# A change to a kernel

A Trainium2 kernel in raw Bass. Each change is traced through the code before it is run; then its result is given, and at the end why.

## The inputs

From the reference program:

~~~python
kernel_name = 'mk_early_fusion_embed_d1_tok_img256_r4_35f27a'
~~~

The reference program's inputs, by name, type and shape:

~~~text
x: float32 [8, 64, 64, 3]
x_txt: int32 [8, 512]
fside_BS_continuous_positions: float32 [8, 512]
L0_tok_fc0_w: float32 [3, 64]
L0_tok_fc0_b: float32 [64]
L0_tok_w1r: float32 [4, 64, 64, 16, 16]
L0_tok_w1i: float32 [4, 64, 64, 16, 16]
L0_tok_w2r: float32 [4, 64, 64, 16, 16]
L0_tok_w2i: float32 [4, 64, 64, 16, 16]
L0_tok_pw_w: float32 [4, 64, 64]
L0_tok_pw_b: float32 [4, 64]
L0_tok_gamma: float32 [4, 64]
L0_tok_beta: float32 [4, 64]
L0_tok_fc1_w: float32 [64, 128]
L0_tok_fc1_b: float32 [128]
L0_tok_fc2_w: float32 [128, 1]
L0_tok_fc2_b: float32 [1]
L0_txt_emb: float32 [64, 64]
L0_txt_locality_shapes: float32 [64, 4]
L0_txt_w1: float32 [128, 64, 7]
L0_txt_b1: float32 [128]
L0_txt_w2: float32 [64, 128, 5]
L0_txt_b2: float32 [64]
L0_txt_w3: float32 [1, 64, 3]
L0_txt_b3: float32 [1]
L0_txt_multiscale_widths: float32 [4]
L0_txt_scale_weights: float32 [4]
L0_attn_A_diag: float32 [64]
L0_attn_G_diag: float32 [64]
L0_attn_dt: float32 [64]
L0_attn_Bmat: float32 [64, 64, 2]
L0_attn_Cmat: float32 [64, 64, 2]
L0_attn_D: float32 [64]
L0_ffn_router_w1: float32 [64, 32]
L0_ffn_router_b1: float32 [32]
L0_ffn_router_w2: float32 [32, 6]
L0_ffn_router_b2: float32 [6]
L0_ffn_expert_w1: float32 [6, 64, 64]
L0_ffn_expert_b1: float32 [6, 64]
L0_ffn_expert_w2: float32 [6, 64, 64]
L0_ffn_expert_b2: float32 [6, 64]
L0_ffn_expert_w3: float32 [6, 64, 64]
L0_ffn_expert_b3: float32 [6, 64]
~~~

## The kernel

This version passes the check below. Parts that the changes do not touch are left out, as marked.

~~~python
from contextlib import ExitStack
import concourse.bass as bass
from concourse import mybir
import numpy as np
F32 = mybir.dt.float32
I32 = mybir.dt.int32
ALU = mybir.AluOpType
ACT = mybir.ActivationFunctionType
AX_X = mybir.AxisListType.X
P = 128
B, BP = 8, 4
X = Y = 64
C = D = 64
LAYERS = 4
KX, KY = 32, 16
PX = X * Y
NPAIR = X // 2
S = 512
ST = S // P
SCALES = 4
L = X + S
TILES = B * L // P
TT = B * ST
T = 16
CH = S // T
E, EP = 6, 3
EPS = 1e-5
TWO_PI_IN = 2 * np.pi * (1 - 2.0 ** -21)
NS = 8
NW = 8
WC = KX * C // 2
TILES_OF_CONSTANTS = {
    "main": [("ident", 128), ("dft_y", 64), ("dft_x", 128), ("idft_x", 256), ("idft_y", 256)],
    "text": [("cw1", 512), ("cb1", 1), ("cw2", 320), ("cb2", 1), ("cw3", 6), ("cb3", 1), ("emb", 68),
             ("vocab", 1), ("bytepos", ST), ("widths", SCALES), ("swts", SCALES), ("fc0", 128), ("fc0_b", 1),
             ("agd", 3)],
    "tail": [("fc1", 256), ("fc1_b", 1), ("fc2", 15), ("fc2_b", 1), ("eye2", 64), ("bmat", 256), ("cmat", 128), ("dvec", 64), ("rw1", 32), ("rb1", 1),
             ("rw2", 6), ("ew1", 384), ("eb1", 3), ("ew2", 384), ("eb2", 3), ("ew3", 384), ("eb3", 64)],
}
AT, WIDTH = {}, {}
for _tile, _cols in TILES_OF_CONSTANTS.items():
# ... lines 42 to 46 left out
UNITS = 16
AT_STEP = {}
# ... lines 49 to 56 left out
STEPS = KY + 2
FORWARD_X = [(2, 3), (4, 5), (6, 7), (8, 9), (10, 11), (12,), (13,), (14,), (15,)] + [()] * (STEPS - 9)
INVERSE_X = [()] * 9 + [(0, 1), (2, 3), (4, 5), (6, 7), (8, 9), (10, 11), (12, 13), (), (14, 15)]
READ_Z = [(), (0,), (1,), (2,), (3,)] + [()] * 5 + [(4, 5), (6, 7), (8, 9), (10, 11), (12, 13), (14,), (15,), ()]
ODD_POWERS = [(3, 1), (5, 3), (9, 4), (13, 3)]
GA = 8
def build_program(nc, xs, toks, pos, cmain, ctext, ctail, lconst, wspec, out):
    nc.disable_value_cache = True
    with ExitStack() as ctx:
        def sb(name, shape, dt=F32):
            return ctx.enter_context(nc.sbuf_tensor(name, shape, dt))
        def sem(name):
            return ctx.enter_context(nc.semaphore(name))
# ... lines 70 to 72 left out
        stage = sb("stage", [P, 6 * 512])
# ... lines 74 to 84 left out
        cst = sb("cst", [P, WIDTH["main"]])
# ... lines 86 to 88 left out
        banks = [ctx.enter_context(nc.psum_tensor(f"bank{i}", [P, 512], F32)) for i in range(8)]
        zdram = nc.dram_tensor("zdram", (KY, 8, 4, 16, 64), F32).ap()
# ... lines 91 to 95 left out
        NY = 2
        ys = [stage[:, 512 * (4 + i):512 * (5 + i)] for i in range(NY)]
        OB = (4, 5, 6, 0, 1, 2)
        NO = len(OB)
        ab1 = abuf[:, :, :].rearrange("p a n -> p (a n)")
        hb1 = hbuf[:, :, :].rearrange("p a n -> p (a n)")
        sp1 = big[:, :]
        csts = {"main": cst, "text": ab1[:, 4608:4608 + WIDTH["text"]], "tail": ab1[:, 5632:5632 + WIDTH["tail"]]}
        def c(name, rows=slice(0, P), lo=0, n=None):
            tile, a, b = AT[name]
            return csts[tile][rows, a + lo:(b if n is None else a + lo + n)]
        xt = [big[:, NW * WC + 512 * i:NW * WC + 512 * (i + 1)] for i in range(4)]
        XB = (0, 1, 4, 5)
# ... lines 109 to 130 left out
        ln_dve = sem("ln_dve"); ln_act = sem("ln_act"); tp_mm = sem("tp_mm"); tp_out = sem("tp_out")
        pw_mm = sem("pw_mm"); pw_out = sem("pw_out"); bu_mm = sem("bu_mm"); bu_out = sem("bu_out")
        st_mm = sem("st_mm"); st_out = sem("st_out"); ke_mm = sem("ke_mm"); ke_out = sem("ke_out")
# ... lines 134 to 136 left out
        tp2_mm = sem("tp2_mm"); tp2_out = sem("tp2_out")
        rh_mm = sem("rh_mm"); rh_act = sem("rh_act"); lg_mm = sem("lg_mm"); gate = sem("gate")
# ... lines 139 to 148 left out
        eb3, rb3 = (x[:, :, :].rearrange("p a n -> p (a n)").rearrange("p (t d) -> p t d", d=D) for x in (eb, rb))
        NH = 8
# ... lines 151 to 155 left out
        lnv = kb[:, 8 * D:8 * D + 8 * TILES].rearrange("p (k t) -> p k t", t=TILES)
        sx = sp1[:, 4096:4096 + 16 * S]
        sx4 = sx.rearrange("p (g c j) -> p g c j", c=CH, j=T)
        si = sp1[:, 0:16 * X].rearrange("p (g t) -> p g t", t=X)
        pm = amps[:, :, :].rearrange("p t d -> p (t d)").rearrange("p (k n) -> p k n", n=P)
        ph = ab1[:, 4608:4608 + 4 * P].rearrange("p (k n) -> p k n", n=P)
        qm = [x[:, P * i:P * (i + 1)] for x in (xd, posb) for i in range(4)]
        ends = stage[:, 1024:1536].rearrange("p (g c) -> p g c", c=CH)
        carry = stage[:, 1536:2048].rearrange("p (g c) -> p g c", c=CH)
        co = tv[:, 10, 8:22]
        def power(e):
            return pm[:, 2 ** e - 1, :] if e <= 4 else ph[:, e - 5, :]
        un = sp1[:, 4096:4096 + TILES * D].rearrange("p (t d) -> p t d", d=D)
        w1 = sp1[:, 6400:6400 + TILES * D].rearrange("p (t d) -> p t d", d=D)
        h2 = sp1[:, 1024:1024 + TILES * D].rearrange("p (t d) -> p t d", d=D)
        u2t = ab1[0:64, 0:B * L]
        gtt = ab1[64:70, 0:B * L]
        wr1 = sp1[:, 8704:11204]
        lg = wr1[:, 0:216].rearrange("p (t e) -> p t e", e=E)
        pr = wr1[:, 216:432].rearrange("p (t e) -> p t e", e=E)
        gv = wr1[:, 432:432 + 216 * 6].rearrange("p (k t e) -> p k t e", k=6, e=E)
        gs = wr1[:, 1728:1728 + 12 * TILES].rearrange("p (k t) -> p k t", t=TILES)
        gates = wr1[:, 2200:2200 + TILES * (E + 1)].rearrange("p (t e) -> p t e", e=E + 1)
        rh = [stage[0:33, 512 * i:512 * (i + 1)] for i in range(2)]
        NM = EP * TILES // 4
        ha = hb1[:, 0:512 * NM]
        hr = [hb1[:, 512 * (NM + i):512 * (NM + i + 1)] for i in range(4)]
# ... lines 183 to 185 left out
        def bc(v, n):
            return v.unsqueeze(2).to_broadcast([P, v.shape[1], n])
        def spectrum_parts(ky):
            src = banks[4 + ky % 2][:, :].rearrange("p (b k) -> p b k", b=BP)
            for part in range(2):
                for b2 in range(2):
                    yield (spec[64 * part:64 * part + 64, ky % NS, :, b2::2].rearrange("p k b -> p b k"),
                           src[64 * b2:64 * b2 + 64, :, 64 * part:64 * part + 64])
        def spectrum_room(eng, l, ky):
            eng.wait_ge(f2_mm, 16 * l + ky + 1)
            if ky >= NS:
                eng.wait_ge(mix_mm, 32 * l + NW + 2 * (ky - NS + 1))
        def rows_done(eng, l, g):
            eng.wait_ge(xt_dve, (GA + 16) * l + (2 * g + 2 if g < GA else GA + g + 1))
            if g >= GA:
                eng.wait_ge(xt_act, (16 - GA) * l + g - GA + 1)
        def y_done(eng, l, g):
            if g < GA:
                eng.wait_ge(af_dve, GA * l + g + 1)
            else:
                eng.wait_ge(af_act, (16 - GA) * l + g - GA + 1)
        def spectrum_done(eng, l, n):
            eng.wait_ge(s_dve, 8 * l + (n + 1) // 2)
            if n > 1:
                eng.wait_ge(s_act, 8 * l + n // 2)
        block = ctx.enter_context(nc.Block())
        @block.sync
        def _(sp):
            sp.dma_start(csts["text"], ctext).then_inc(text_in, 16)
            for b in range(B):
# ... lines 216 to 220 left out
                if b in (0, 1, 3, 5):
# ... lines 222 to 225 left out
                    sp.wait_ge(x_in, 16 * (bp + 1))
            sp.dma_start(cst[:, :], cmain).then_inc(const_in, 16)
            with sp.Fori(0, LAYERS) as l:
                def weights(n):
                    used = sp.snap(32 * l + n + 1)
                    if n == 0:
                        moved = sp.snap(l + 1)
                        sp.wait_ge(inverse_in, moved)
                    sp.wait_ge(mix_mm, used)
                    sp.wait_ge(const_in, 16)
                    sp.dma_start(wring[:, n % NW, :], wspec[bass.ds(2 * KY * l + n, 1)].rearrange("l p n -> (l p) n")
                                 ).then_inc(w_in[n % NW], 16)
                def positions(i):
                    sp.dma_start(posb[:, :], pos[bass.ds(2 * l + i, 1), :].to_broadcast([P, S])).then_inc(pos_in, 16)
# ... lines 240 to 249 left out
                def z_read(ky):
                    stored, used = sp.snap(64 * (4 * l + ky // 4 + 1)), sp.snap(16 * l + ky - 3)
                    sp.wait_ge(z_out[ky % 4], stored)
                    if ky >= 4:
                        sp.wait_ge(i1_mm, used)
                    sp.dma_start(z2[ky % 4], zdram[ky].rearrange("k q (r b) o -> (k q r) (b o)", r=2)
                                 ).then_inc(z_in[ky % 4], 16)
# ... lines 257 to 287 left out
        def _(pool):
# ... lines 289 to 297 left out
            G = nc.gpsimd.tensor_tensor
            with pool.Fori(0, LAYERS) as l:
                def unit_sum(m):
                    e, t = eb[:, m % 2, :], m // 2
                    pool.wait_ge(product, 16 * l + m + 1)
                    if m % 2 == 0:
                        pool.wait_ge(field_mm, 8 * l + t + 1)
                        G(basis[:, :], e[:, 0:S], e[:, S:2 * S], ALU.add).then_inc(e_free, 1)
                        nc.gpsimd.tensor_copy(ampr[:, t % 2, :], amps[:, bass.ds(8 * l + t, 1), :].rearrange("p a d -> p (a d)")
                                              ).then_inc(pstep, 1)
                    else:
                        G(e[:, 0:S], e[:, 0:S], e[:, S:2 * S], ALU.add).then_inc(pstep, 1)
                        pool.wait_ge(pstep, 16 * l + 2 * t + 2)
                        G(basis[:, :], basis[:, :], e[:, 0:S], ALU.add).then_inc(summed, 1)
# ... lines 312 to 325 left out
        def _(dve):
            links = [0]
            def link(ins):
                links[0] += 1
                ins.then_inc(vch, 1)
                dve.wait_ge(vch, links[0])
            V = nc.vector
# ... lines 333 to 393 left out
            CHAINED = 32
# ... lines 395 to 397 left out
                def chain(ins):
                    chained[0] += 1
                    ins.then_inc(dstep, 1)
                    dve.wait_ge(dstep, CHAINED * l + chained[0])
                def of_byte(v):
                    return v[:, bass.ds(8 * l + t, 1)]
# ... lines 404 to 430 left out
            with dve.Fori(0, LAYERS) as l:
# ... lines 432 to 444 left out
                def spectrum(ky):
                    spectrum_room(dve, l, ky)
                    for dst, src in spectrum_parts(ky):
                        ins = V.tensor_copy(dst, src)
                    ins.then_inc(s_dve, 1)
# ... lines 450 to 475 left out
                dve.wait_ge(bn_dve, 6 * l + 3)
                V.tensor_tensor(bn[:, 8:9], bn[:, 5:6], bn[:, 6:7], ALU.add).then_inc(bn_dve, 1)
                dve.wait_ge(bn_act, l + 1)
                V.reciprocal(bn[:, 10:11], bn[:, 9:10]).then_inc(bn_dve, 1)
# ... lines 480 to 490 left out
            V.tensor_scalar(pm[:, 0, 64:128], c("eye2"), o(11), None, ALU.mult)
            V.tensor_scalar(qm[0][:, 0:64], c("eye2"), o(12), None, ALU.mult)
            V.tensor_scalar(qm[0][:, 64:128], c("eye2"), o(13), None, ALU.mult).then_inc(pw_out, 1)
            for e in range(1, 9):
                dve.wait_ge(pw_mm, e)
                if e < 8:
                    V.tensor_copy(qm[e], banks[4][:, P:2 * P])
                V.tensor_copy(power(e), banks[4][:, 0:P]).then_inc(pw_out, 1)
            for i, (k, n) in enumerate(ODD_POWERS):
                dve.wait_ge(pw_mm, 9 + i)
                V.tensor_copy(pm[:, k - 1:k - 1 + n, :], banks[4 + i % 2][:, 0:P * n].rearrange("p (k n) -> p k n", n=P)
                              ).then_inc(pw_out, 1)
            im = c("cmat", lo=64, n=64)
            link(V.tensor_scalar(im, im, -1.0, None, ALU.mult))
            def layer_norm(src, dst, tmp, tiles, k):
                v = lambda i: lnv[:, i, tiles]
                link(V.reduce_sum(v(0), src, AX_X))
                link(V.tensor_scalar(v(1), v(0), 1.0 / D, None, ALU.mult))
                link(V.tensor_tensor(dst, src, bc(v(1), D), ALU.subtract))
                link(V.tensor_tensor(tmp, dst, dst, ALU.mult))
                link(V.reduce_sum(v(2), tmp, AX_X))
                V.tensor_scalar(v(3), v(2), 1.0 / D, EPS, ALU.mult, ALU.add).then_inc(ln_dve, 1)
                dve.wait_ge(ln_act, k)
                link(V.reciprocal(v(5), v(4)))
                V.tensor_tensor(dst, dst, bc(v(5), D), ALU.mult).then_inc(ln_dve, 1)
            dve.wait_ge(field_out, B)
            layer_norm(tok[:, 0:TT, :], un_t, w1_t, slice(0, TT), 1)
# ... lines 518 to 520 left out
            for m in range(16):
                dve.wait_ge(bu_mm, m + 1)
                V.tensor_scalar(sx[:, S * m:S * (m + 1)], banks[6 + m % 2][:, :], o(0), None, ALU.mult).then_inc(bu_out, 1)
            def image_tokens(half):
                dve.wait_ge(fc2_mm, 8 * (half + 1))
                for q in range(4):
                    r = slice(32 * q, 32 * q + 8)
                    ins = V.tensor_scalar(ft[half][r, :], banks[4 + half][r, :], c("fc2_b", r), None, ALU.add)
                ins.then_inc(ft_ready, 1)
            for j in range(1, T):
                dve.wait_ge(st_mm, j)
                V.tensor_tensor(sx4[:, :, :, j], banks[6][:, :].rearrange("p (g c) -> p g c", c=CH), sx4[:, :, :, j],
                                ALU.add).then_inc(st_out, 1)
                if j == 5:
                    image_tokens(0)
            dve.wait_ge(st_out, T - 1)
            V.tensor_copy(ends, sx4[:, :, :, T - 1]).then_inc(ke_out, 1)
            for i in range(5):
                d = 2 ** i
                dve.wait_ge(ke_mm, i + 1)
                V.tensor_tensor(ends[:, :, d:CH], banks[7][:, 0:16 * (CH - d)].rearrange("p (g c) -> p g c", g=16),
                                ends[:, :, d:CH], ALU.add).then_inc(ke_out, 1)
            image_tokens(1)
            dve.wait_ge(img_in, 16 * B)
            layer_norm(tok[:, TT:TILES, :], un_i, w1_i, slice(TT, TILES), 2)
            dve.wait_ge(tpi_mm, 1)
            V.tensor_copy(ut[:, B * S:B * L], banks[0][0:64, :]).then_inc(tpi_out, 1)
            dve.wait_ge(bi_out, 2)
            for i in range(6):
                d = 2 ** i
                for ri in range(2):
                    dve.wait_ge(ki_mm, 2 * i + ri + 1)
                    V.tensor_tensor(si[:, 8 * ri:8 * ri + 8, d:X],
                                    banks[2 * (i % 2) + ri][:, 0:8 * (X - d)].rearrange("p (g t) -> p g t", g=8),
                                    si[:, 8 * ri:8 * ri + 8, d:X], ALU.add).then_inc(ki_out, 1)
            dve.wait_ge(ki_out, 12)
            V.tensor_copy(carry[:, :, 0], si[:, :, X - 1]).then_inc(cy_out, 1)
# ... lines 558 to 562 left out
            dve.wait_ge(cy_out, 6)
            V.tensor_tensor(carry[:, :, 1:CH], carry[:, :, 1:CH], ends[:, :, 0:CH - 1], ALU.add).then_inc(cy_out, 1)
            for j in range(T):
                dve.wait_ge(fx_mm, j + 1)
                V.tensor_tensor(sx4[:, :, :, j], banks[j % 4][:, :].rearrange("p (g c) -> p g c", g=16),
                                sx4[:, :, :, j], ALU.add).then_inc(fx_out, 1)
            dve.wait_ge(skip, 2)
            for g in range(5):
                w = w1_t[:, 8 * g:8 * g + 8, :] if g < 4 else w1_i
                n = 8 if g < 4 else 4
                dve.wait_ge(ao_mm, g + 1)
                V.tensor_tensor(h2[:, 8 * g:8 * g + n, :], banks[g][:, 0:64 * n].rearrange("p (t d) -> p t d", d=D),
                                w, ALU.add).then_inc(ao_out, 1)
            dve.wait_ge(ao_out, 5)
            layer_norm(h2, un, w1, slice(0, TILES), 3)
            for g in range(9):
                dve.wait_ge(tp2_mm, g + 1)
                V.tensor_copy(u2t[:, 512 * g:512 * (g + 1)], banks[g % 4][0:64, :]).then_inc(tp2_out, 1)
            dve.wait_ge(lg_mm, 9)
            link(V.tensor_copy(lg, banks[6][:, 0:216].rearrange("p (t e) -> p t e", e=E)))
            mx, sm, rs, p1, p2, seen = (gs[:, k] for k in range(6))
            link(V.tensor_reduce(mx, lg, axis=AX_X, op=ALU.max))
            V.tensor_tensor(lg, lg, bc(mx, E), ALU.subtract).then_inc(gate, 1)
            dve.wait_ge(gate_act, 1)
            link(V.reduce_sum(sm, pr, AX_X))
# ... lines 588 to 610 left out
            V.memset(gates[:, :, 0], 1.0)
            V.tensor_tensor(gates[:, :, 1:E + 1], gv[:, 0], gv[:, 3], ALU.add).then_inc(gate, 1)
            dve.wait_ge(gate, 3)
            for g in range(9):
                dve.wait_ge(gt_mm, g + 1)
                V.tensor_copy(gtt[:, 512 * g:512 * (g + 1)], banks[7 - g % 2][0:E, :]).then_inc(gt_out, 1)
            for n in range(10):
                if n < 9:
                    for t in range(4):
# ... lines 620 to 623 left out
                        V.tensor_tensor(prod[n % 2][:, t], banks[4 + t][:, 0:(E + 1) * D].rearrange("p (e d) -> p e d", d=D),
                                        gates[:, i, :].unsqueeze(2).to_broadcast([P, E + 1, D]), ALU.mult).then_inc(gated, 1)
                if n:
                    w = w1[:, 4 * n - 4:4 * n, :]
# ... lines 628 to 633 left out
        def _(act):
            A = nc.scalar.activation
            act.wait_ge(text_in, 16)
            act.wait_ge(pad0, 2)
            def lift(n):
                xg, bp = n % 8, n // 8
                act.wait_ge(fc0_mm, n + 1)
                A(hbuf[:, bp, 512 * xg:512 * (xg + 1)], banks[4 + n % 2][:, :], ACT.Identity,
                  bias=c("fc0_b")).then_inc(fc0_act, 1)
# ... lines 643 to 685 left out
            def field_down(l, i):
                act.wait_ge(field_mm, 8 * l + 4 * i + 5)
                A(fieldt[:, :], banks[7][0:64, :], ACT.Copy).then_inc(field_sb, 1)
            def field_tokens(l, i):
                act.wait_ge(field_tr, 2 * l + i + 1)
                A(tok[:, bass.ds(8 * l + 4 * i, ST), :], banks[7][:, 0:ST * D].rearrange("p (t d) -> p t d", d=D),
                  ACT.Copy).then_inc(field_out, 1)
            with act.Fori(0, LAYERS) as l:
# ... lines 694 to 703 left out
                def spectrum(ky):
                    spectrum_room(act, l, ky)
                    for dst, src in spectrum_parts(ky):
                        ins = A(dst, src, ACT.Copy)
                    ins.then_inc(s_act, 1)
                def y_move(ky):
                    act.wait_ge(ys_ready, 16 * l + ky + 1)
                    act.dma_start(abuf[ky::16, :, :].rearrange("p a n -> p (a n)"), ys[ky % NY]).then_inc(y_in[ky % NY], 16)
                spectrum(1)
                for step in range(STEPS):
# ... lines 714 to 717 left out
                    for ky in INVERSE_X[step]:
                        act.wait_ge(i1_mm, 16 * l + ky + 1)
                        if ky >= NY:
                            act.wait_ge(y_in[ky % NY], 16 * (KY // NY * l + ky // NY))
                        A(ys[ky % NY], banks[2 + ky % 2][:, :], ACT.Copy).then_inc(ys_ready, 1)
                        if ky:
                            y_move(ky - 1)
                y_move(KY - 1)
                act.wait_ge(lc_in, 16 * (l + 1))
                for q in range(32):
                    xg, bp = q // BP, q % BP
                    act.wait_ge(o_mm, 32 * l + q + 1)
                    A(hbuf[:, bp, 512 * xg:512 * (xg + 1)], banks[OB[q % NO]][:, :], ACT.Identity,
                      bias=lcst[:, 128:129]).then_inc(o_act, 1)
                    basis_part(l, "out", q)
                    if q == 2:
# ... lines 734 to 736 left out
                act.wait_ge(bn_dve, 6 * l + 4)
                A(bn[:, 9:10], bn[:, 8:9], ACT.Sqrt).then_inc(bn_act, 1)
                field_down(l, 1)
                act.wait_ge(bn_dve, 6 * l + 6)
                act.wait_ge(o_act, 32 * l + 32)
                for g in range(16):
                    px = hbuf[:, :, 256 * g:256 * (g + 1)]
                    A(px, px, ACT.Gelu, scale=bn[:, 11:12], bias=bn[:, 13:14]).then_inc(h_ready, 1)
                    if g == 2:
                        field_tokens(l, 1)
            act.wait_ge(ln_dve, 1)
            A(lnv[:, 4, 0:TT], lnv[:, 3, 0:TT], ACT.Sqrt).then_inc(ln_act, 1)
            act.wait_ge(tail_in, 16)
            for n in range(64):
                act.wait_ge(fc1_mm, n + 1)
                if n >= NH and n % 4 == 0:
                    act.wait_ge(fc2_mm, (n - NH) // 4 + 1)
                A(hid[n % NH], banks[n % 4][:, :], ACT.Gelu, bias=c("fc1_b")).then_inc(fc1_act, 1)
            act.wait_ge(ln_dve, 3)
            A(lnv[:, 4, TT:TILES], lnv[:, 3, TT:TILES], ACT.Sqrt).then_inc(ln_act, 1)
            for ri in range(2):
                act.wait_ge(bi_mm, ri + 1)
                A(si[:, 8 * ri:8 * ri + 8, :], banks[2 + ri][:, :].rearrange("p (g t) -> p g t", t=X), ACT.Copy,
                  scale=co[:, 0:1]).then_inc(bi_out, 1)
            act.wait_ge(ln_dve, 5)
            A(lnv[:, 4], lnv[:, 3], ACT.Sqrt).then_inc(ln_act, 1)
            for n in range(9):
                act.wait_ge(rh_mm, n + 1)
                if n >= 2:
                    act.wait_ge(lg_mm, n - 1)
                else:
                    nc.scalar.activation(rh[n][32:33, :], cst[32:33, 0:512], ACT.Copy, scale=0.0, bias=1.0)
                A(rh[n % 2][0:32, :], banks[4 + n % 2][0:32, :], ACT.Relu, bias=c("rb1", slice(0, 32))).then_inc(rh_act, 1)
            for m in range(NM + 1):
                if m < NM:
                    act.wait_ge(e1_mm, m + 1)
                    if m >= 4:
                        act.wait_ge(e2_mm, m - 3)
                    A(hr[m % 4], banks[m % 2][:, :], ACT.Relu, bias=c("eb1", lo=m % EP, n=1)).then_inc(e1_act, 1)
                if m:
                    act.wait_ge(e2_mm, m)
                    A(ha[:, 512 * (m - 1):512 * m], banks[2 + (m - 1) % 2][:, :], ACT.Relu,
                      bias=c("eb2", lo=(m - 1) % EP, n=1)).then_inc(e2_act, 1)
                if m == 1:
                    act.wait_ge(gate, 1)
                    A(pr, lg, ACT.Exp).then_inc(gate_act, 1)
                if m == 9:
                    act.wait_ge(gate, 2)
                    A(gs[:, 7], gs[:, 6], ACT.Exp).then_inc(gate_act, 1)
        @block.tensor
        def _(pe):
            mm, tr = nc.tensor.matmul, nc.tensor.transpose
            pe.wait_ge(text_in, 16)
            def lift(n):
                xg, bp = n % 8, n // 8
                if xg == 0:
                    pe.wait_ge(x_in, 16 * (bp + 1))
                if n >= 2:
                    pe.wait_ge(fc0_act, n - 1)
                mm(banks[4 + n % 2][:, :], c("fc0", slice(0, 6)), xin[bp % 2][:, 512 * xg:512 * (xg + 1)],
                   start=True, stop=True).then_inc(fc0_mm, 1)
            for q in range(BP):
                for i in range(2):
# ... lines 800 to 833 left out
            def field(l, t):
                pe.wait_ge(summed, 8 * l + t + 2)
                if t == ST:
                    pe.wait_ge(field_out, 2 * l + 1)
                mm(banks[7][0:D, :], ampr[:, t % 2, :], basis[:, :], start=(t % ST == 0), stop=(t % ST == ST - 1)
                   ).then_inc(field_mm, 1)
            def field_transpose(l, i):
                pe.wait_ge(field_sb, 2 * l + i + 1)
                for pt in range(ST):
                    ins = mm(banks[7][:, D * pt:D * (pt + 1)], fieldt[:, P * pt:P * (pt + 1)], c("ident", slice(0, D), n=D),
                             start=True, stop=True)
                ins.then_inc(field_tr, 1)
            def basis_part(l, stage_name, step):
                m, part = AT_STEP.get((stage_name, step), (0, ""))
                if "p" in part and m < UNITS and m % 2 and m >= 3:
                    field(l, (m - 3) // 2)
            with pe.Fori(0, LAYERS) as l:
                def to_rows(xp):
                    if xp % 2 == 0:
                        pe.wait_ge(h_ready, 16 * l + xp // 2 + 1)
                    if xp >= 4 and xp % 2 == 0:
                        rows_done(pe, l, xp // 2 - 2)
                    for bp in range(BP):
                        ins = tr(banks[XB[xp % 4]][:, P * bp:P * (bp + 1)], hbuf[:, bp, P * xp:P * (xp + 1)], c("ident"))
                    ins.then_inc(t_mm, 1)
# ... lines 859 to 874 left out
                def forward_x(ky):
                    if ky >= 2:
                        spectrum_done(pe, l, ky - 1)
                    for bp in range(BP):
                        ins = mm(banks[4 + ky % 2][:, P * bp:P * (bp + 1)], abuf[:, ky, P * bp:P * (bp + 1)],
                                 c("dft_x"), start=True, stop=True)
                    ins.then_inc(f2_mm, 1)
                def inverse_x(pair):
                    for ky in pair:
                        pe.wait_ge(z_in[ky % 4], 16 * (4 * l + ky // 4 + 1))
                    lo = 512 * (2 + pair[0] // 2 % 2)
                    for ky in pair:
                        if ky >= 2:
                            pe.wait_ge(ys_ready, 16 * l + ky - 1)
                        mm(banks[2 + ky % 2][:, :], c("idft_x", lo=P * (ky % 2), n=P), stage[:, lo:lo + 512],
                           start=True, stop=True).then_inc(i1_mm, 1)
                def pointwise(q):
                    xg, bp = q // BP, q % BP
                    mm(banks[OB[q % NO]][:, :], lcst[:, 0:P], hbuf[:, bp, 512 * xg:512 * (xg + 1)], start=True, stop=False)
# ... lines 894 to 942 left out
                ins.then_inc(bn_mm, 1)
                field(l, 2 * ST - 1)
                field_transpose(l, 1)
            for e in range(1, 9):
                pe.wait_ge(pw_out, e)
                ins = mm(banks[4][:, 0:P], qm[e - 1], power(e - 1), start=True, stop=True)
                if e < 8:
                    ins = mm(banks[4][:, P:2 * P], power(e - 1), qm[e - 1], start=True, stop=True)
                ins.then_inc(pw_mm, 1)
            for i, (k, n) in enumerate(ODD_POWERS):
                pe.wait_ge(pw_out, 9 + i)
                e = k.bit_length() - 1
                lo = k - 2 ** e
                mm(banks[4 + i % 2][:, 0:P * n], qm[e], pm[:, lo - 1:lo - 1 + n, :].rearrange("p k n -> p (k n)"),
                   start=True, stop=True).then_inc(pw_mm, 1)
            def text_part(n):
                if n in range(12, 20):
                    g = n - 12
                    if g == 0:
                        pe.wait_ge(pw_out, 9 + len(ODD_POWERS))
                        pe.wait_ge(ln_dve, 2)
                    elif g >= 2:
                        pe.wait_ge(tp_out, g - 1)
                    for k in range(4):
                        ins = tr(banks[6 + g % 2][0:64, P * k:P * (k + 1)], un_t[:, 4 * g + k, :], c("ident"))
                    ins.then_inc(tp_mm, 1)
                if n in range(20, 28):
                    for m in (2 * n - 40, 2 * n - 39):
                        if m == 0:
                            pe.wait_ge(tp_out, B)
                        elif m >= 2:
                            pe.wait_ge(bu_out, m - 1)
                        mm(banks[6 + m % 2][:, :], c("bmat", slice(0, 64), lo=P * (m // B), n=P),
                           ut[:, S * (m % B):S * (m % B + 1)], start=True, stop=True).then_inc(bu_mm, 1)
                if n >= 32 and n % 2 == 0 and n // 2 - 15 < T:
                    j = n // 2 - 15
                    if j == 1:
                        pe.wait_ge(bu_out, 16)
                    else:
                        pe.wait_ge(st_out, j - 1)
                    mm(banks[6][:, :], power(0), sx4[:, :, :, j - 1], start=True, stop=True).then_inc(st_mm, 1)
            pe.wait_ge(tail_in, 16)
            pe.wait_ge(h_ready, 16 * (LAYERS + 1))
            def head2(k):
                half, xg = k // 8, k % 8
                pe.wait_ge(fc1_act, 4 * k + 4)
                for q in range(4):
                    ins = mm(banks[4 + half][32 * q:32 * q + 8, :], c("fc2", lo=7 - xg, n=8), hid[(4 * k + q) % NH],
                             start=(xg == 0), stop=(xg == 7))
                ins.then_inc(fc2_mm, 1)
            for n in range(64):
# ... lines 994 to 997 left out
                mm(banks[n % 4][:, :], c("fc1", lo=P * (b % 2), n=P), hbuf[:, b // 2, 512 * xg:512 * (xg + 1)],
                   start=True, stop=True).then_inc(fc1_mm, 1)
                if n >= 4 and q == 1:
                    head2(k - 1)
                text_part(n)
            head2(15)
            for i in range(5):
                pe.wait_ge(ke_out, i + 1)
                mm(banks[7][:, 0:16 * (CH - 2 ** i)], power(4 + i), ends[:, :, 0:CH - 2 ** i], start=True, stop=True
                   ).then_inc(ke_mm, 1)
            pe.wait_ge(ln_dve, 4)
            for k in range(4):
                ins = tr(banks[0][0:64, P * k:P * (k + 1)], un_i[:, k, :], c("ident"))
            ins.then_inc(tpi_mm, 1)
            pe.wait_ge(tpi_out, 1)
            for ri in range(2):
                mm(banks[2 + ri][:, :], c("bmat", slice(0, 64), lo=P * ri, n=P), ut[:, B * S:B * L],
                   start=True, stop=True).then_inc(bi_mm, 1)
            pe.wait_ge(bi_out, 2)
            for i in range(6):
                d = 2 ** i
                for ri in range(2):
                    if i:
                        pe.wait_ge(ki_out, 2 * i - 1 + ri)
                    mm(banks[2 * (i % 2) + ri][:, 0:8 * (X - d)], power(i), si[:, 8 * ri:8 * ri + 8, 0:X - d],
                       start=True, stop=True).then_inc(ki_mm, 1)
            for i in range(5):
                pe.wait_ge(cy_out, i + 1)
# ... lines 1026 to 1028 left out
            for j in range(T):
                if j >= 4:
                    pe.wait_ge(fx_out, j - 3)
                mm(banks[j % 4][:, :], pm[:, j, :], carry, start=True, stop=True).then_inc(fx_mm, 1)
            pe.wait_ge(fx_out, T)
            for i in range(TILES):
# ... lines 1035 to 1043 left out
                                 start=(ri == 0), stop=(ri == 1))
                if i % 8 == 7 or i == TILES - 1:
                    ins.then_inc(ao_mm, 1)
            pe.wait_ge(ln_dve, 6)
            for g in range(9):
                if g >= 4:
                    pe.wait_ge(tp2_out, g - 3)
                for k in range(4):
                    ins = tr(banks[g % 4][0:64, P * k:P * (k + 1)], un[:, 4 * g + k, :], c("ident"))
                ins.then_inc(tp2_mm, 1)
            pe.wait_ge(tp2_out, 9)
            def cols(n):
                return u2t[:, 512 * n:512 * (n + 1)]
            def logits(n):
                pe.wait_ge(rh_act, n + 1)
                for k in range(4):
                    i = 4 * n + k
                    ins = mm(banks[6][:, E * i:E * (i + 1)], rh[n % 2][:, P * k:P * (k + 1)], c("rw2", slice(0, 33)),
                             start=True, stop=True)
                ins.then_inc(lg_mm, 1)
            for n in range(9):
                if n >= 2:
                    pe.wait_ge(rh_act, n - 1)
                mm(banks[4 + n % 2][0:32, :], c("rw1", slice(0, 64)), cols(n), start=True, stop=True).then_inc(rh_mm, 1)
                if n:
                    logits(n - 1)
            logits(8)
            def gates_to_rows():
                pe.wait_ge(gate, 3)
                for g in range(9):
                    if g >= 2:
                        pe.wait_ge(gt_out, g - 1)
                    for k in range(4):
                        ins = tr(banks[7 - g % 2][0:E, P * k:P * (k + 1)], gates[:, 4 * g + k, 1:E + 1], c("ident"))
                    ins.then_inc(gt_mm, 1)
                pe.wait_ge(gt_out, 9)
            def outputs(n):
                for t in range(4):
                    if n:
                        pe.wait_ge(gated, 4 * (n - 1) + t + 1)
                    for k in range(EP):
                        m = EP * n + k
                        mm(banks[4 + t][:, D + P * k:D + P * (k + 1)], ha[:, 512 * m + P * t:512 * m + P * (t + 1)],
                           c("ew3", lo=P * k, n=P), start=True, stop=True)
                    mm(banks[4 + t][:, 0:D], gtt[:, 512 * n + P * t:512 * n + P * (t + 1)],
                       c("eb3", slice(64, 70)), start=True, stop=True).then_inc(e3_mm, 1)
            for m in range(NM + 1):
                if m < NM:
                    if m >= 2:
                        pe.wait_ge(e1_act, m - 1)
                    mm(banks[m % 2][:, :], c("ew1", slice(0, 64), lo=P * (m % EP), n=P), cols(m // EP),
                       start=True, stop=True).then_inc(e1_mm, 1)
                if m:
                    pe.wait_ge(e1_act, m)
                    if m >= 3:
                        pe.wait_ge(e2_act, m - 2)
                    mm(banks[2 + (m - 1) % 2][:, :], c("ew2", lo=P * ((m - 1) % EP), n=P), hr[(m - 1) % 4],
                       start=True, stop=True).then_inc(e2_mm, 1)
                if m == 15:
                    gates_to_rows()
# ... lines 1104 to 1135 left out
def kernel(**inputs):
# ... lines 1137 to 1142 left out
    ff = {k[7:]: v for k, v in a.items() if k.startswith("L0_ffn_")}
    f4 = np.float32
    csts = {tile: np.zeros((P, w), f4) for tile, w in WIDTH.items()}
    def put(name, v, row=0, col=0):
        v = v.reshape(v.shape[0], -1)
        tile, lo, _ = AT[name]
        lo += col
        csts[tile][row:row + v.shape[0], lo:lo + v.shape[1]] = v
# ... lines 1151 to 1178 left out
    put("cb1", tx["b1"][:, None]); put("cb2", np.tile(tx["b2"][:, None], (2, 1)))
# ... lines 1180 to 1185 left out
    put("bmat", at["Bmat"][:, :, 0].T, 0, 0); put("bmat", at["Bmat"][:, :, 1].T, 0, P)
    put("cmat", at["Cmat"][:, :, 0].T, 64, 0); put("cmat", at["Cmat"][:, :, 1].T, 64, 64)
    put("dvec", np.broadcast_to(at["D"][None], (P, D)))
    put("rw1", ff["router_w1"]); put("rb1", ff["router_b1"][:, None])
    put("rw2", ff["router_w2"]); put("rw2", ff["router_b2"][None], 32)
    put("eb3", ff["expert_b3"], 64)
    lc = np.zeros((LAYERS, P, 131), f4)
    for b2 in range(2):
# ... lines 1194 to 1205 left out
    args = [nc.dram_tensor(k, v.shape, mybir.dt.from_np(v.dtype), kind="ExternalInput").ap() for k, v in arrays.items()]
    out = nc.dram_tensor("out", (B, L, D), F32, kind="ExternalOutput").ap()
# ... lines 1208 to 1211 left out
~~~

## The check

Each version is built for the chip and then run in the instruction-level simulator with its race detector on. The run must end, and the outputs must be finite and agree with the reference within bounds. A version can fail by a data race, a semaphore race, a deadlock, NaN or inf, wrong values, a read of memory that it has not written, or a refusal by the build. The simulator fills memory that was never written with NaN and refuses most reads of bytes that still belong to an earlier tile. The race detector takes semaphore waits and drains, with what follows from them, as order. Queue order serves between TensorE's matmuls and transposes, except in the row-tile case below; on another engine it does not order a compute instruction's write after an earlier compute instruction's read, whatever the distance. It also counts as data races, when nothing orders them, two engines on one PSUM bank and 32-partition quadrant, reads included; two matmuls from different row tiles of one tiling mode into one bank and quadrant; and two Pool instructions in which different Q7 cores both read or both write the same 16 partitions, the cores being counted from each operand's start partition. A wait on an engine's compute instruction covers its earlier compute instructions. Most reads of SBUF or PSUM bytes last written under another tensor's name are refused, padding included.

## Change 1, to the kernel above

~~~diff
--- before.py
+++ after.py
@@ -35,7 +35,7 @@
              ("vocab", 1), ("bytepos", ST), ("widths", SCALES), ("swts", SCALES), ("fc0", 128), ("fc0_b", 1),
              ("agd", 3)],
     "tail": [("fc1", 256), ("fc1_b", 1), ("fc2", 15), ("fc2_b", 1), ("eye2", 64), ("bmat", 256), ("cmat", 128), ("dvec", 64), ("rw1", 32), ("rb1", 1),
-             ("rw2", 6), ("ew1", 384), ("eb1", 3), ("ew2", 384), ("eb2", 3), ("ew3", 384), ("eb3", 64)],
+             ("rw2", 24), ("rb2", 6), ("ew1", 384), ("eb1", 3), ("ew2", 384), ("eb2", 3), ("ew3", 384), ("eb3", 64)],
 }
 AT, WIDTH = {}, {}
 for _tile, _cols in TILES_OF_CONSTANTS.items():
@@ -59,6 +59,8 @@
 INVERSE_X = [()] * 9 + [(0, 1), (2, 3), (4, 5), (6, 7), (8, 9), (10, 11), (12, 13), (), (14, 15)]
 READ_Z = [(), (0,), (1,), (2,), (3,)] + [()] * 5 + [(4, 5), (6, 7), (8, 9), (10, 11), (12, 13), (14,), (15,), ()]
 ODD_POWERS = [(3, 1), (5, 3), (9, 4), (13, 3)]
+POWER_ROUNDS = 8 + len(ODD_POWERS)
+SCAN_AT = 23
 GA = 8
 def build_program(nc, xs, toks, pos, cmain, ctext, ctail, lconst, wspec, out):
     nc.disable_value_cache = True
@@ -165,7 +167,8 @@
         co = tv[:, 10, 8:22]
         def power(e):
             return pm[:, 2 ** e - 1, :] if e <= 4 else ph[:, e - 5, :]
-        un = sp1[:, 4096:4096 + TILES * D].rearrange("p (t d) -> p t d", d=D)
+        un = hb1[:, 0:TILES * D].rearrange("p (t d) -> p t d", d=D)
+        sq = hb1[:, TILES * D:2 * TILES * D].rearrange("p (t d) -> p t d", d=D)
         w1 = sp1[:, 6400:6400 + TILES * D].rearrange("p (t d) -> p t d", d=D)
         h2 = sp1[:, 1024:1024 + TILES * D].rearrange("p (t d) -> p t d", d=D)
         u2t = ab1[0:64, 0:B * L]
@@ -176,7 +179,7 @@
         gv = wr1[:, 432:432 + 216 * 6].rearrange("p (k t e) -> p k t e", k=6, e=E)
         gs = wr1[:, 1728:1728 + 12 * TILES].rearrange("p (k t) -> p k t", t=TILES)
         gates = wr1[:, 2200:2200 + TILES * (E + 1)].rearrange("p (t e) -> p t e", e=E + 1)
-        rh = [stage[0:33, 512 * i:512 * (i + 1)] for i in range(2)]
+        rh = [stage[:, 512 * i:512 * (i + 1)] for i in range(3)]
         NM = EP * TILES // 4
         ha = hb1[:, 0:512 * NM]
         hr = [hb1[:, 512 * (NM + i):512 * (NM + i + 1)] for i in range(4)]
@@ -491,15 +494,16 @@
             V.tensor_scalar(pm[:, 0, 64:128], c("eye2"), o(11), None, ALU.mult)
             V.tensor_scalar(qm[0][:, 0:64], c("eye2"), o(12), None, ALU.mult)
             V.tensor_scalar(qm[0][:, 64:128], c("eye2"), o(13), None, ALU.mult).then_inc(pw_out, 1)
-            for e in range(1, 9):
-                dve.wait_ge(pw_mm, e)
-                if e < 8:
-                    V.tensor_copy(qm[e], banks[4][:, P:2 * P])
-                V.tensor_copy(power(e), banks[4][:, 0:P]).then_inc(pw_out, 1)
-            for i, (k, n) in enumerate(ODD_POWERS):
-                dve.wait_ge(pw_mm, 9 + i)
-                V.tensor_copy(pm[:, k - 1:k - 1 + n, :], banks[4 + i % 2][:, 0:P * n].rearrange("p (k n) -> p k n", n=P)
-                              ).then_inc(pw_out, 1)
+            def power_round(i):
+                dve.wait_ge(pw_mm, i)
+                if i <= 8:
+                    if i < 8:
+                        V.tensor_copy(qm[i], banks[7][:, P:2 * P])
+                    V.tensor_copy(power(i), banks[7][:, 0:P]).then_inc(pw_out, 1)
+                else:
+                    k, n = ODD_POWERS[i - 9]
+                    V.tensor_copy(pm[:, k - 1:k - 1 + n, :], banks[7][:, 0:P * n].rearrange("p (k n) -> p k n", n=P)
+                                  ).then_inc(pw_out, 1)
             im = c("cmat", lo=64, n=64)
             link(V.tensor_scalar(im, im, -1.0, None, ALU.mult))
             def layer_norm(src, dst, tmp, tiles, k):
@@ -527,19 +531,29 @@
                     r = slice(32 * q, 32 * q + 8)
                     ins = V.tensor_scalar(ft[half][r, :], banks[4 + half][r, :], c("fc2_b", r), None, ALU.add)
                 ins.then_inc(ft_ready, 1)
-            for j in range(1, T):
+            def step(j):
                 dve.wait_ge(st_mm, j)
                 V.tensor_tensor(sx4[:, :, :, j], banks[6][:, :].rearrange("p (g c) -> p g c", c=CH), sx4[:, :, :, j],
                                 ALU.add).then_inc(st_out, 1)
-                if j == 5:
-                    image_tokens(0)
-            dve.wait_ge(st_out, T - 1)
-            V.tensor_copy(ends, sx4[:, :, :, T - 1]).then_inc(ke_out, 1)
-            for i in range(5):
+            def span(i):
+                if i == 0:
+                    dve.wait_ge(st_out, T - 1)
+                    V.tensor_copy(ends, sx4[:, :, :, T - 1]).then_inc(ke_out, 1)
                 d = 2 ** i
                 dve.wait_ge(ke_mm, i + 1)
                 V.tensor_tensor(ends[:, :, d:CH], banks[7][:, 0:16 * (CH - d)].rearrange("p (g c) -> p g c", g=16),
                                 ends[:, :, d:CH], ALU.add).then_inc(ke_out, 1)
+            for n in range(SCAN_AT, 64):
+                k = (n - SCAN_AT) // 2 + 1
+                if n % 2:
+                    if k <= POWER_ROUNDS:
+                        power_round(k)
+                elif k < T:
+                    step(k)
+                elif k < T + 5:
+                    span(k - T)
+                if n == 42:
+                    image_tokens(0)
             image_tokens(1)
             dve.wait_ge(img_in, 16 * B)
             layer_norm(tok[:, TT:TILES, :], un_i, w1_i, slice(TT, TILES), 2)
@@ -573,13 +587,18 @@
                 dve.wait_ge(ao_mm, g + 1)
                 V.tensor_tensor(h2[:, 8 * g:8 * g + n, :], banks[g][:, 0:64 * n].rearrange("p (t d) -> p t d", d=D),
                                 w, ALU.add).then_inc(ao_out, 1)
+                if g == 1:
+                    dve.wait_ge(ao_out, 2)
+                    layer_norm(h2[:, 0:16, :], un[:, 0:16, :], sq[:, 0:16, :], slice(0, 16), 3)
             dve.wait_ge(ao_out, 5)
-            layer_norm(h2, un, w1, slice(0, TILES), 3)
-            for g in range(9):
-                dve.wait_ge(tp2_mm, g + 1)
-                V.tensor_copy(u2t[:, 512 * g:512 * (g + 1)], banks[g % 4][0:64, :]).then_inc(tp2_out, 1)
-            dve.wait_ge(lg_mm, 9)
-            link(V.tensor_copy(lg, banks[6][:, 0:216].rearrange("p (t e) -> p t e", e=E)))
+            layer_norm(h2[:, 16:TILES, :], un[:, 16:TILES, :], sq[:, 16:TILES, :], slice(16, TILES), 4)
+            for g in range(3):
+                q = 4 if g < 2 else 1
+                dve.wait_ge(lg_mm, g + 1)
+                ins = V.tensor_tensor(lg[:, 16 * g:16 * g + 4 * q, :].rearrange("p (q k) e -> p q k e", q=q),
+                                      banks[4][:, 96 * g:96 * g + 24 * q].rearrange("p (k q e) -> p q k e", k=4, e=E),
+                                      c("rb2").unsqueeze(1).unsqueeze(1).to_broadcast([P, q, 4, E]), ALU.add)
+            link(ins)
             mx, sm, rs, p1, p2, seen = (gs[:, k] for k in range(6))
             link(V.tensor_reduce(mx, lg, axis=AX_X, op=ALU.max))
             V.tensor_tensor(lg, lg, bc(mx, E), ALU.subtract).then_inc(gate, 1)
@@ -759,14 +778,16 @@
                 A(si[:, 8 * ri:8 * ri + 8, :], banks[2 + ri][:, :].rearrange("p (g t) -> p g t", t=X), ACT.Copy,
                   scale=co[:, 0:1]).then_inc(bi_out, 1)
             act.wait_ge(ln_dve, 5)
-            A(lnv[:, 4], lnv[:, 3], ACT.Sqrt).then_inc(ln_act, 1)
-            for n in range(9):
-                act.wait_ge(rh_mm, n + 1)
-                if n >= 2:
-                    act.wait_ge(lg_mm, n - 1)
-                else:
-                    nc.scalar.activation(rh[n][32:33, :], cst[32:33, 0:512], ACT.Copy, scale=0.0, bias=1.0)
-                A(rh[n % 2][0:32, :], banks[4 + n % 2][0:32, :], ACT.Relu, bias=c("rb1", slice(0, 32))).then_inc(rh_act, 1)
+            A(lnv[:, 4, 0:16], lnv[:, 3, 0:16], ACT.Sqrt).then_inc(ln_act, 1)
+            act.wait_ge(ln_dve, 7)
+            A(lnv[:, 4, 16:TILES], lnv[:, 3, 16:TILES], ACT.Sqrt).then_inc(ln_act, 1)
+            for g in range(9):
+                act.wait_ge(tp2_mm, g + 1)
+                A(u2t[:, 512 * g:512 * (g + 1)], banks[5 + g % 3][0:64, :], ACT.Copy).then_inc(tp2_out, 1)
+            for g in range(3):
+                rows = slice(0, P if g < 2 else 32)
+                act.wait_ge(rh_mm, g + 1)
+                A(rh[g][rows, :], banks[g][rows, :], ACT.Relu, bias=c("rb1", rows)).then_inc(rh_act, 1)
             for m in range(NM + 1):
                 if m < NM:
                     act.wait_ge(e1_mm, m + 1)
@@ -943,44 +964,53 @@
                 ins.then_inc(bn_mm, 1)
                 field(l, 2 * ST - 1)
                 field_transpose(l, 1)
-            for e in range(1, 9):
-                pe.wait_ge(pw_out, e)
-                ins = mm(banks[4][:, 0:P], qm[e - 1], power(e - 1), start=True, stop=True)
-                if e < 8:
-                    ins = mm(banks[4][:, P:2 * P], power(e - 1), qm[e - 1], start=True, stop=True)
+            def power_round(i):
+                pe.wait_ge(pw_out, i)
+                if i <= 8:
+                    ins = mm(banks[7][:, 0:P], qm[i - 1], power(i - 1), start=True, stop=True)
+                    if i < 8:
+                        ins = mm(banks[7][:, P:2 * P], power(i - 1), qm[i - 1], start=True, stop=True)
+                else:
+                    k, n = ODD_POWERS[i - 9]
+                    e = k.bit_length() - 1
+                    lo = k - 2 ** e
+                    ins = mm(banks[7][:, 0:P * n], qm[e], pm[:, lo - 1:lo - 1 + n, :].rearrange("p k n -> p (k n)"),
+                             start=True, stop=True)
                 ins.then_inc(pw_mm, 1)
-            for i, (k, n) in enumerate(ODD_POWERS):
-                pe.wait_ge(pw_out, 9 + i)
-                e = k.bit_length() - 1
-                lo = k - 2 ** e
-                mm(banks[4 + i % 2][:, 0:P * n], qm[e], pm[:, lo - 1:lo - 1 + n, :].rearrange("p k n -> p (k n)"),
-                   start=True, stop=True).then_inc(pw_mm, 1)
             def text_part(n):
-                if n in range(12, 20):
-                    g = n - 12
+                if n in range(6, 14):
+                    g = n - 6
                     if g == 0:
-                        pe.wait_ge(pw_out, 9 + len(ODD_POWERS))
                         pe.wait_ge(ln_dve, 2)
                     elif g >= 2:
                         pe.wait_ge(tp_out, g - 1)
                     for k in range(4):
                         ins = tr(banks[6 + g % 2][0:64, P * k:P * (k + 1)], un_t[:, 4 * g + k, :], c("ident"))
                     ins.then_inc(tp_mm, 1)
-                if n in range(20, 28):
-                    for m in (2 * n - 40, 2 * n - 39):
+                if n in range(14, 22):
+                    for m in (2 * n - 28, 2 * n - 27):
                         if m == 0:
                             pe.wait_ge(tp_out, B)
                         elif m >= 2:
                             pe.wait_ge(bu_out, m - 1)
                         mm(banks[6 + m % 2][:, :], c("bmat", slice(0, 64), lo=P * (m // B), n=P),
                            ut[:, S * (m % B):S * (m % B + 1)], start=True, stop=True).then_inc(bu_mm, 1)
-                if n >= 32 and n % 2 == 0 and n // 2 - 15 < T:
-                    j = n // 2 - 15
-                    if j == 1:
-                        pe.wait_ge(bu_out, 16)
-                    else:
-                        pe.wait_ge(st_out, j - 1)
-                    mm(banks[6][:, :], power(0), sx4[:, :, :, j - 1], start=True, stop=True).then_inc(st_mm, 1)
+                if n >= SCAN_AT:
+                    i = (n - SCAN_AT) // 2 + 1
+                    if n % 2:
+                        if i <= POWER_ROUNDS:
+                            power_round(i)
+                    elif i < T:
+                        if i == 1:
+                            pe.wait_ge(bu_out, 16)
+                        else:
+                            pe.wait_ge(st_out, i - 1)
+                        mm(banks[6][:, :], power(0), sx4[:, :, :, i - 1], start=True, stop=True).then_inc(st_mm, 1)
+                    elif i < T + 5:
+                        k = i - T
+                        pe.wait_ge(ke_out, k + 1)
+                        mm(banks[7][:, 0:16 * (CH - 2 ** k)], power(4 + k), ends[:, :, 0:CH - 2 ** k],
+                           start=True, stop=True).then_inc(ke_mm, 1)
             pe.wait_ge(tail_in, 16)
             pe.wait_ge(h_ready, 16 * (LAYERS + 1))
             def head2(k):
@@ -1001,10 +1031,6 @@
                     head2(k - 1)
                 text_part(n)
             head2(15)
-            for i in range(5):
-                pe.wait_ge(ke_out, i + 1)
-                mm(banks[7][:, 0:16 * (CH - 2 ** i)], power(4 + i), ends[:, :, 0:CH - 2 ** i], start=True, stop=True
-                   ).then_inc(ke_mm, 1)
             pe.wait_ge(ln_dve, 4)
             for k in range(4):
                 ins = tr(banks[0][0:64, P * k:P * (k + 1)], un_i[:, k, :], c("ident"))
@@ -1044,30 +1070,28 @@
                                  start=(ri == 0), stop=(ri == 1))
                 if i % 8 == 7 or i == TILES - 1:
                     ins.then_inc(ao_mm, 1)
-            pe.wait_ge(ln_dve, 6)
             for g in range(9):
-                if g >= 4:
-                    pe.wait_ge(tp2_out, g - 3)
+                if g in (0, 4):
+                    pe.wait_ge(ln_dve, 6 if g == 0 else 8)
+                if g >= 3:
+                    pe.wait_ge(tp2_out, g - 2)
                 for k in range(4):
-                    ins = tr(banks[g % 4][0:64, P * k:P * (k + 1)], un[:, 4 * g + k, :], c("ident"))
+                    ins = tr(banks[5 + g % 3][0:64, P * k:P * (k + 1)], un[:, 4 * g + k, :], c("ident"))
                 ins.then_inc(tp2_mm, 1)
             pe.wait_ge(tp2_out, 9)
             def cols(n):
                 return u2t[:, 512 * n:512 * (n + 1)]
-            def logits(n):
-                pe.wait_ge(rh_act, n + 1)
+            for g in range(3):
+                for q in range(4 if g < 2 else 1):
+                    ins = mm(banks[g][32 * q:32 * q + 32, :], c("rw1", slice(0, 64)), cols(4 * g + q), start=True, stop=True)
+                ins.then_inc(rh_mm, 1)
+            for g in range(3):
+                rows, w = slice(0, P if g < 2 else 32), 24 if g < 2 else E
+                pe.wait_ge(rh_act, g + 1)
                 for k in range(4):
-                    i = 4 * n + k
-                    ins = mm(banks[6][:, E * i:E * (i + 1)], rh[n % 2][:, P * k:P * (k + 1)], c("rw2", slice(0, 33)),
-                             start=True, stop=True)
+                    ins = mm(banks[4][:, 96 * g + w * k:96 * g + w * (k + 1)], rh[g][rows, P * k:P * (k + 1)],
+                             c("rw2", rows, n=w), start=True, stop=True)
                 ins.then_inc(lg_mm, 1)
-            for n in range(9):
-                if n >= 2:
-                    pe.wait_ge(rh_act, n - 1)
-                mm(banks[4 + n % 2][0:32, :], c("rw1", slice(0, 64)), cols(n), start=True, stop=True).then_inc(rh_mm, 1)
-                if n:
-                    logits(n - 1)
-            logits(8)
             def gates_to_rows():
                 pe.wait_ge(gate, 3)
                 for g in range(9):
@@ -1186,8 +1210,10 @@
     put("bmat", at["Bmat"][:, :, 0].T, 0, 0); put("bmat", at["Bmat"][:, :, 1].T, 0, P)
     put("cmat", at["Cmat"][:, :, 0].T, 64, 0); put("cmat", at["Cmat"][:, :, 1].T, 64, 64)
     put("dvec", np.broadcast_to(at["D"][None], (P, D)))
-    put("rw1", ff["router_w1"]); put("rb1", ff["router_b1"][:, None])
-    put("rw2", ff["router_w2"]); put("rw2", ff["router_b2"][None], 32)
+    put("rw1", ff["router_w1"]); put("rb1", np.tile(ff["router_b1"][:, None], (4, 1)))
+    for q in range(4):
+        put("rw2", ff["router_w2"], 32 * q, E * q)
+    put("rb2", np.broadcast_to(ff["router_b2"][None], (P, E)))
     put("eb3", ff["expert_b3"], 64)
     lc = np.zeros((LAYERS, P, 131), f4)
     for b2 in range(2):
~~~

### Trace

1. The hunks in order.
- Constants: `rw2` 6→24 columns, new `rb2` of 6, both in "tail".
- New `POWER_ROUNDS` = 8 + 4 = 12 and `SCAN_AT = 23`.
- `un` moves from `sp1` to `hb1[:, 0:2304]`; new `sq` at `hb1[:, 2304:4608]`; `rh` becomes three full-height slices of `stage`.
- Vector: the power loops become `power_round(i)` on bank 7; the steps on bank 6 and the spans on bank 7 are interleaved with it over n = 23..63; `image_tokens(0)` at n = 42.
- Vector: the last norm is split at tile 16; the `tp2` copies leave; logits are added to `rb2` from bank 4 in three pieces.
- Scalar: two Sqrts, nine copies into `u2t` from banks 5..7, three Relus from banks 0..2.
- Tensor: the powers move into `text_part`; transposes start at n = 6 and `bmat` products at n = 14; the spans leave the place after `head2(15)`; router products go to banks 0..2, logits to bank 4.
- Host: `rb1` tiled four times, `rw2` block-diagonal, `rb2` broadcast.

2. Does the tail still fit? Its columns are 256+1+15+1+64+256+128+64+32+1+24+6+384+3+384+3+384+64 = 2070, so it ends at 5632 + 2070 = 7702. `abuf` is indexed `[:, ky, ...]` with ky to 15 and 512 columns, which is 8192. The text tile starts at 4608 and `ph` ends at 5120, both below 5632. It fits. `rb2` is written on the host by `put("rb2", ...)` over all 128 rows and arrives with `ctail`.

3. Do the loop indices agree on both engines? On Tensor, `i = (n - SCAN_AT) // 2 + 1`. n = 23 gives power 1; n = 24 gives step 1; n = 25 power 2; n = 45 power 12; n = 47 gives 13, skipped. Even n = 52 gives step 15; n = 54 gives i = 16, span 0; n = 62 gives i = 20, span 4. Vector uses the same formula and reaches the same bodies in the same order. Round 1 needs `pw_out` 1, from the `qm[0]` write; round 9 needs 9, from the copy after round 8. Counts match, so no deadlock arises here. `power(4 + k)` is complete by n = 37, long before span 0.

4. Bank 7 at the seam between the `bmat` products and the first power round. The range is n = 14..21 with m = 2n−28, 2n−27. First trip n = 14: m = 0 (wait `tp_out` B) on bank 6, m = 1 on bank 7. Middle n = 17: m = 6, 7, waiting `bu_out` 5 and 6. Last n = 21: m = 14 on bank 6 after `bu_out` 13, m = 15 on bank 7 after `bu_out` 14. Vector then reads it with `V.tensor_scalar(sx[:, S * m:S * (m + 1)], banks[6 + m % 2][:, :], ...)`, raising `bu_out` to 16.
Now n = 22 does nothing in `text_part`, and n = 23 calls `power_round(1)`. Its only wait is `pe.wait_ge(pw_out, i)` with i = 1, then `mm(banks[7][:, 0:P], qm[0], power(0), ...)`. `pw_out` reached 1 at the `qm[0][:, 64:128]` write, before the first `layer_norm` and before any `bu` read. So what orders the matmul after Vector's read of bank 7 for m = 15?

5. Candidates. `pe.wait_ge(bu_out, 16)` stands in step 1, at n = 24, one trip too late. The last `bu_out` wait before n = 23 is 14, which covers m up to 13. The first-layer products at n = 22 and 23 and `head2` wait on `fc1_act`, which Scalar raises; in that loop Scalar waits on `fc1_mm` and `fc2_mm`, both Tensor counters, and nothing from Vector. Lines 994 to 997 are left out; the printed lines after them use only `b`, `q`, `k`, `xg`, and a guess about them is not made. The removed code had `pe.wait_ge(pw_out, 9 + len(ODD_POWERS))` before the text work and powers in banks 4 and 5, so no such seam stood there.
Nothing printed orders the write of bank 7 columns 0..127 after Vector's read of the whole bank. The same columns are involved too: besides the bank conflict, the values for m = 15 could be overwritten. The Trainium skill's PSUM page states that TensorE writing while VectorE reads one bank and quadrant is a collision, not an arbitrated stall.

6. Later seams on bank 7. Round i+1 waits `pw_out` i+1, after Vector's copy of round i. Span 0 waits `ke_out` 1, which follows on Vector both `st_out` 15 and the copy of round 12. These close. Bank 6 likewise: step 1 waits `bu_out` 16.

7. Logits in bank 4. For g = 0 Tensor writes `banks[4][:, 0:96]` and increments `lg_mm` to 1; then, after only `pe.wait_ge(rh_act, 2)`, it writes columns 96..191 of the same bank. Vector on `dve.wait_ge(lg_mm, 1)` reads columns 0..95 of bank 4, all four quadrants. Does anything hold the g = 1 matmuls until that read ends, or hold the read until `lg_mm` 3? `rh_act` is raised by Scalar, which waits only on `rh_mm` there. No. g = 2 against the read of g = 1 is the same. Disjoint columns do not help, since the rule goes by bank and quadrant. A second unordered pair, certain from the printed lines.

8. Router rows. `banks[g][32 * q:32 * q + 32, :]` uses a 64-row stationary operand from partition 0, so the four products are column tiles of one row position, in separate quadrants. Scalar reads after `rh_mm` g+1, once all four are issued; banks differ by g. `e1` and `e2` reuse banks 0..2 only after `rh_act` 3, already waited by Tensor. This closes.

9. Split norm. `ln_dve` goes 5, 6 for tiles 0..15 and 7, 8 for the rest; Scalar waits 5 and 7; `ln_act` reaches 3 and 4, matching k = 3, 4. Transposes g = 0..3 read tiles 0..15 after 6, g = 4..8 after 8. `tp2` on banks 5..7: g ≥ 3 waits `tp2_out` g−2, the copy of g−3. The `ha` writes over `un` and `sq` follow `tp2_out` 9 on Tensor and `ln_dve` 7 on Scalar. `rh[2]` shares `stage` columns 1024..1535 with `ends`, whose last reader is Vector before `ao_out`, covered by `ln_dve` 7. All close.

10. Weighing. Counts and spaces agree, so no hang or refusal is visible. Two pairs stay unordered: the first power matmul on bank 7 against Vector's last `bu` read (step 5), met first, and the logits of later groups on bank 4 against Vector's read of earlier ones (step 7), which lies wholly in printed lines. The forecast is a data race in PSUM.

Verdict before the run: it fails with a data race (chance of passing: 4 in 100).

### Result

The version failed with a data race.

~~~text
PsumBankConflict: PSUM bank conflict (core 0): DVE READ(bank7) and the earlier PE WRITE(bank7) both use PSUM bank 7, partitions 0-31, and nothing orders them: the earlier instruction is PE instruction #3742 and engine DVE is only synchronized with PE instructions through #3738.
Prior Instruction I-8558 :  PE Matmult out=[dt.float32@bank7_set+128:[[512, 128], [1, 128]]] in=[dt.float32@xd_set:[[512, 128], [1, 128]], dt.float32@amps_set:[[2048, 128], [1, 128]]] start_tensor_calc=True stop_tensor_calc=True tile_size=(128, 128) tile_position=(0, 0)  update:S[pw_mm]++1
Current Instruction I-3610 : DVE TensorScalarPtr wait:S[bu_mm]>=16 out=[dt.float32@big_set+11776:[[12288, 128], [1, 512]]] in=[dt.float32@bank7_set:[[512, 128], [1, 512]], dt.float32@tv_set+328:[[384, 128], [1, 1]]] op0=AluOpType.mult reverse0=False op1=AluOpType.bypass reverse1=False apply_transpose=False is_tensor_scalar_addr=False is_scalar_tensor_tensor=False is_tensor_tensor_scan=False negate_second_output=False  update:S[bu_out]++1
~~~

## Trying a fix

Steps 4 and 5 found it: PE instruction #3742, round 1's second product, writes `bank7` while the `S[bu_mm]>=16` read is unordered after #3738. `power_round(1)` needs `bu_out` 16. Step 7's bank 4 reads need `lg_mm` 3, so that no logits matmul follows them.

~~~diff
--- before.py
+++ after.py
@@ -595,5 +595,5 @@
             for g in range(3):
                 q = 4 if g < 2 else 1
-                dve.wait_ge(lg_mm, g + 1)
+                dve.wait_ge(lg_mm, 3)
                 ins = V.tensor_tensor(lg[:, 16 * g:16 * g + 4 * q, :].rearrange("p (q k) e -> p q k e", q=q),
                                       banks[4][:, 96 * g:96 * g + 24 * q].rearrange("p (k q e) -> p q k e", k=4, e=E),
@@ -998,4 +998,6 @@
                 if n >= SCAN_AT:
                     i = (n - SCAN_AT) // 2 + 1
+                    if n == SCAN_AT:
+                        pe.wait_ge(bu_out, 16)
                     if n % 2:
                         if i <= POWER_ROUNDS:
~~~

At n = 23 Tensor now waits for all 16 `bu` reads. Their matmuls were issued by n = 21 and Vector reads them before its first power round, so the wait can end. Vector reads bank 4 only after the third logits increment, and no logits matmul needs those reads. No count or space changes. The remaining risk is an overlap of moved buffers with names defined in left-out lines. Chance of passing: 84 in 100.

The patched version passed the check.

The pass confirms the two waits together; no run tested either alone, and the patched version was not run on a chip. It cures both pairs. The `lg_mm` wait gives up the overlap of Vector's first two additions with later logits matmuls. The split router products and the powers interleaved with the scan stay. The `pe.wait_ge(bu_out, 16)` in step 1 is now redundant. No further place to mend shows in the printed lines.

## Why change 1 failed

By the check, two engines on one PSUM bank and quadrant must be ordered, and disjoint columns do not help. In the starting kernel the powers used banks 4 and 5, and the text work began after `pe.wait_ge(pw_out, 9 + len(ODD_POWERS))`. The logits went to bank 6, and Vector read them once, after `lg_mm` 9. A chip would be harmed too: the Trainium skill's PSUM page says colliding readers mostly get wrong data, and here an early write also replaces products not yet read.

The trace in hindsight. The forecast was right. Steps 4 and 5 decided it. The message names the second matmul of the round, on columns 128 to 255; the first, on columns 0 to 127, which step 5 weighed, is just as unordered. Step 8 speaks of four products and "all four" for every group, but g = 2 has one. Step 2 gave only the start of the text tile: its 1054 columns end at 5662, past the tail's start at 5632. They did so in the starting kernel too, and the load of the tail stands in left-out lines. Its words that the "first-layer products at n = 22 and 23" wait on `fc1_act` rest on left-out lines; for `head2` the wait is printed.

The result settles the doubt on bank 7. Step 7's pair in bank 4 was never reported by a run, because the patched version, the first without the bank 7 fault, also waits for `lg_mm` 3. The pair rests on the printed lines.

To carry over. When a change moves products into a PSUM bank that an earlier phase used, check that their first write is ordered, by its own wait or by an earlier one, after the other engine's last access to that bank in the same quadrants. A wait one trip later in the same loop comes too late. When one read of a bank is split into several, check each early piece against the later writes to that bank.
